# A change to a kernel

A Trainium2 kernel in raw Bass. Each change is traced through the code before it is run; then its result is given, and at the end why.

## The inputs

From the reference program:

~~~python
kernel_name = 'mk_conv_attn_hybrid_d2_conv_nchw128_r2_0a0b21'
~~~

The reference program's inputs, by name, type and shape:

~~~text
x: float32 [8, 64, 32, 32]
L0_conv_w_off1: float32 [18, 64, 3, 3]
L0_conv_b_off1: float32 [18]
L0_conv_w_dc1: float32 [64, 64, 3, 3]
L0_conv_g1: float32 [64]
L0_conv_beta1: float32 [64]
L0_conv_m1: float32 [64]
L0_conv_v1: float32 [64]
L0_conv_w_off2: float32 [18, 64, 3, 3]
L0_conv_b_off2: float32 [18]
L0_conv_w_dc2: float32 [64, 64, 3, 3]
L0_conv_g2: float32 [64]
L0_conv_beta2: float32 [64]
L0_conv_m2: float32 [64]
L0_conv_v2: float32 [64]
L1_attn_Wq: float32 [512, 64]
L1_attn_Wk: float32 [512, 64]
L1_attn_Wv: float32 [512, 64]
L1_attn_Wu: float32 [64, 512]
L1_attn_bu: float32 [64]
L1_ffn_gate_w: float32 [32, 64]
L1_ffn_gate_b: float32 [32]
L1_ffn_weight1: float32 [32, 65, 256]
L1_ffn_weight2: float32 [32, 257, 64]
~~~

## The kernel

This version passes the check below. Parts that the changes do not touch are left out, as marked.

~~~python
import concourse.bass as bass
from concourse import mybir
from contextlib import ExitStack
import numpy as np
F32 = mybir.dt.float32
F16 = mybir.dt.float16
BF16 = mybir.dt.bfloat16
I32 = mybir.dt.int32
U16 = mybir.dt.uint16
ALU = mybir.AluOpType
ACT = mybir.ActivationFunctionType
AX = mybir.AxisListType
NIMG, C, H, W = 8, 64, 32, 32
PAIRS = NIMG // 2
P = 128
PIX = H * W
TAPS = 9
NOFF = 2 * TAPS
PADR, PADC = 1, 1
HP, WP = H + 2 * PADR, W + 2 * PADC
BANK = 512
EPS_BN = 1e-5
REACHES = [2, 2]
NLOAD = 16 * 9
HALVES, HALF_ROWS = 2, H // 2
TILE_ROWS, TILE_COLS = 4, 8
TR, TC = H // TILE_ROWS, W // TILE_COLS
GUARD = 4
SLOTS, HY_SLOTS = 3, 3
IMAGES = [[0, 2, 1, 3], [5, 7, 4, 6]]
PARTS = 12
ROW_COORD, ROW_MOD, ROW_ONE, ROWS_OFF = 12, 13, 19, 20
OFF_HEAD, OFF_TAIL = 16, 160
MARGIN = 4
FIRST_BANK = 4
OUT_ROWS = 12
VERSIONS, NEAR_VERSIONS = 17, 15
COPIED_FROM, ADDED_FROM = 1, 2
def group_rows(g, axis):
    return slice(32 * (2 * g + axis), 32 * (2 * g + axis) + ROWS_OFF)
class Conv:
    pass
def coords(n):
    tile_row, tap = divmod(n, TAPS)
    return [("x", tap, tile_row), ("y", tap, tile_row)]
FIRST_WEIGHTED = [("w", ky, part, 0) for ky in range(3) for part in range(2)][0:5]
FIRST_COORDS = [("x", tap, -1) for tap in range(3)] + coords(0) + coords(1) + [("x", tap, -1) for tap in range(3, 6)]
AHEAD = 2
STEP_WEIGHTED = {0: (2, 1, 0), 4: (0, 0, 1), 5: (0, 1, 1), 6: (1, 0, 1), 7: (1, 1, 1), 8: (2, 0, 1)}
def step_items(tile_row, tap):
    items = coords(TAPS * tile_row + tap + AHEAD)
    if tap in STEP_WEIGHTED:
        ky, part, later = STEP_WEIGHTED[tap]
        items.append(("w", ky, part, tile_row + later))
    return items
BEFORE_LOOP = len(FIRST_WEIGHTED) + len(FIRST_COORDS)
PER_ROW = sum(len(step_items(0, tap)) for tap in range(TAPS))
ITEMS = FIRST_WEIGHTED + FIRST_COORDS + [
    item for tile_row in range(TR) for tap in range(TAPS) for item in step_items(tile_row, tap)]
EMPTIED_AT = {item: k + 1 for k, item in enumerate(ITEMS)}
assert PER_ROW % 2 == 0
def slot_banks(m, k):
    return m.ps[:, FIRST_BANK + 2 * (k % 2):FIRST_BANK + 2 * (k % 2) + 2, :]
def window(cv):
    return TILE_ROWS + 2 * cv.reach, TILE_COLS + 2 * cv.reach, 2 - cv.reach
def near_columns(cv, c, kx):
    _, cols, ahead = window(cv)
    at = TILE_COLS * c + ahead - 2 * kx
    first = max(at, 0)
    return first, min(at + cols, W) - first, first - at
def weighted_near(nc, m, cv, k, ky, part):
    for col in (2 * part, 2 * part + 1):
        for half in range(2):
            for g in range(2):
                image = IMAGES[g][2 * half]
                rows = slice(C * (image % 2), C * (image % 2) + C)
                last = nc.tensor.matmul(
                    m.ps[C * half:C * half + C, FIRST_BANK + 2 * (k % 2) + g, (col % 2) * 192:(col % 2) * 192 + 192],
                    m.stage[rows, col, 2 * g:2 * g + 2, :].rearrange("p a n -> p (a n)"),
                    cv.w_dc[rows, 3 * ky:3 * ky + 3, :], start=True, stop=True, skip_group_check=True)
    last.then_inc(cv.filled, 1)
def columns_near(nc, m, cv, k, tap, row, n):
    rows, cols, ahead = window(cv)
    kx = tap % 3
    for late in range(2):
        wide = 2 * cv.reach if late else TILE_COLS
        first = MARGIN + row * W + ahead - 2 * kx + TILE_COLS * late
        for g in range(2):
            part = group_rows(g, 1)
            src = m.near_off[part, tap, first:first + n * W].rearrange("p (r c w) -> p r c w", c=TC, w=TILE_COLS)
            dst = slot_banks(m, k)[:, g, 0:n * TC * cols].rearrange("p (r c w) -> p r c w", c=TC, w=cols)
            last = nc.tensor.matmul(dst[:, :, :, TILE_COLS * late:TILE_COLS * late + wide],
# ... lines 93 to 95 left out
def rows_near(nc, m, cv, k, tap):
    n = window(cv)[0]
    for g in range(2):
        part = group_rows(g, 0)
        last = nc.tensor.matmul(slot_banks(m, k)[:, g, 0:n * W], m.near_sel[part, tap // 3, :],
                                m.near_off[part, tap, MARGIN:MARGIN + n * W], start=True, stop=True,
                                skip_group_check=True)
    last.then_inc(cv.filled, 1)
def first_row(cv, tap):
    return window(cv)[2] - 2 * (tap // 3)
def s_rows(m, cv, n):
    rows, cols, _ = window(cv)
    return m.s[:, n % SLOTS, 0:rows * 2 * TC * cols].rearrange("p (r g n) -> p r g n", g=2, n=TC * cols)
def sampler_pe(nc, pe, m, cv):
    old = 2 * cv.reach
    for k, item in enumerate(FIRST_COORDS, len(FIRST_WEIGHTED)):
        kind, tap, tile_row = item
        pe.wait_ge(cv.emptied, k - 1)
        pe.wait_ge(cv.off_near, tap + 1)
        if kind == "y":
            rows_near(nc, m, cv, k, tap)
# ... lines 117 to 120 left out
    with pe.Fori(0, TR) as i:
        k = BEFORE_LOOP
        for t in range(TAPS):
            tap = (t + AHEAD) % TAPS
            pe.wait_ge(cv.emptied, i * PER_ROW + (k - 1))
            pe.wait_ge(cv.off_near, i * TAPS + (t + AHEAD + 1))
            columns_near(nc, m, cv, k, tap, old, TILE_ROWS)
            k += 1
# ... lines 129 to 136 left out
            n = window(cv)[0]
            r0 = TILE_ROWS + first_row(cv, t)
            pe.wait_ge(cv.s_ready, i * (2 * TAPS) + (2 * t + 2))
            for col in range(TC):
# ... lines 141 to 162 left out
def x_block(m, cv, tap, tile_row, first=0, n=TILE_ROWS):
    cols = TC * window(cv)[1]
    at = m.hx_near[:, tile_row % 2, tap, 0:TILE_ROWS * 2 * cols]
    return at.rearrange("p (r g n) -> p r g n", g=2, n=cols)[:, first:first + n, :, :]
def y_rows(m, cv, n):
    rows = window(cv)[0]
    return m.hy_near[:, n % HY_SLOTS, GUARD:GUARD + rows * 2 * W].rearrange("p (r g c) -> p r g c", g=2, c=W)
def weighted_act(nc, act, m, cv, k, ky, part):
    act.wait_ge(cv.filled, k + 1)
    nc.scalar.copy(m.yk[:, ky, :, 2 * part:2 * part + 2, :].rearrange("p g a n -> p g (a n)"),
                   slot_banks(m, k)[:, :, 0:384]).then_inc(cv.emptied, 1)
def columns_act(nc, act, m, cv, k, tap, tile_row):
    act.wait_ge(cv.filled, k + 1)
    n = 2 * cv.reach if tile_row < 0 else TILE_ROWS
    block = x_block(m, cv, tap, tile_row, TILE_ROWS - n, n).rearrange("p r g n -> p g r n")
    cols = TC * window(cv)[1]
    nc.scalar.activation(block, slot_banks(m, k)[:, :, 0:n * cols].rearrange("p g (r n) -> p g r n", n=cols), ACT.Abs
                         ).then_inc(cv.emptied, 1)
def rows_act(nc, act, m, cv, k, n):
    act.wait_ge(cv.filled, k + 1)
    if n >= HY_SLOTS:
        act.wait_ge(cv.s_ready, 2 * (n - HY_SLOTS) + 2)
    rows = window(cv)[0]
    nc.scalar.activation(y_rows(m, cv, n).rearrange("p r g c -> p g r c"),
                         slot_banks(m, k)[:, :, 0:rows * W].rearrange("p g (r c) -> p g r c", c=W), ACT.Abs,
                         bias=m.row_bias[:, n // TAPS:n // TAPS + 1]).then_inc(cv.emptied, 1)
def item_act(nc, act, m, cv, k):
    kind, a, b = ITEMS[k][0:3]
    if kind == "x":
        if b > 0:
            act.wait_ge(cv.s_ready, 2 * (TAPS * (b - 1) + a) + 2)
        columns_act(nc, act, m, cv, k, a, b)
    elif kind == "y":
        rows_act(nc, act, m, cv, k, TAPS * b + a)
    else:
        if ITEMS[k][3]:
            act.wait_ge(cv.sampled, TAPS * (ITEMS[k][3] - 1) + 3 * a + 3)
        weighted_act(nc, act, m, cv, k, a, b)
def out_rows(m, first, n):
    return m.ps[:, 0:PAIRS, first * W:(first + n) * W]
def sum_rows(m, first, n):
    return m.tokens[:, :, first * W:(first + n) * W]
def sampler_act(nc, act, m, cv):
    k = len(FIRST_WEIGHTED)
    for _ in FIRST_COORDS:
        item_act(nc, act, m, cv, k)
        k += 1
    for tile_row in range(TR):
        for t in range(TAPS):
            if t == 2 and tile_row >= 2:
                cv.rows_act(act, tile_row - 2)
            for kind, *_ in step_items(tile_row, t):
                if t == TAPS - 1 and kind == "w" and tile_row < TR - 1:
                    act.wait_ge(cv.sampled, TAPS * (tile_row + 1))
                    first, n = (TILE_ROWS, 2 * TILE_ROWS) if tile_row == 0 else (2 * TILE_ROWS, TILE_ROWS)
                    at = TILE_ROWS * (tile_row - 1) + first
                    nc.scalar.copy(sum_rows(m, at, n), out_rows(m, first, n)).then_inc(cv.copied, 1)
                item_act(nc, act, m, cv, k)
                k += 1
    cv.last_act(act)
def sampler_dve(nc, dve, m, cv):
    rows, cols, ahead = window(cv)
    old = 2 * cv.reach
    hat = (1.0, 1.0, ALU.min, ALU.subtract)
    def hats(n):
        tile_row, tap = divmod(n, TAPS)
        dve.wait_ge(cv.emptied, EMPTIED_AT["x", tap, tile_row])
        x = x_block(m, cv, tap, tile_row)
        nc.vector.tensor_scalar(x, x, *hat).then_inc(cv.hats, 1)
        dve.wait_ge(cv.emptied, EMPTIED_AT["y", tap, tile_row])
        y = y_rows(m, cv, n)
        nc.vector.tensor_scalar(y, y, *hat).then_inc(cv.hats, 1)
    def weights(n):
        tile_row, tap = divmod(n, TAPS)
        if n >= SLOTS:
            dve.wait_ge(cv.sampled, n - SLOTS + 1)
        dve.wait_ge(cv.hats, 5 if n == 0 else 6 + 2 * n + 2)
        for first, count, x in ((0, old, x_block(m, cv, tap, tile_row - 1, TILE_ROWS - old, old)),
                                (old, TILE_ROWS, x_block(m, cv, tap, tile_row))):
            y = m.hy_near[:, n % HY_SLOTS, GUARD + first * 2 * W + ahead - 2 * (tap % 3):]
            y = bass.AP(y.tensor, y.offset, [y.ap[0], [W, 2 * count], [TILE_COLS, TC], [1, cols]])
            dst = s_rows(m, cv, n)[:, first:first + count, :, :]
            nc.vector.tensor_tensor(dst.rearrange("p r g (a c) -> p (r g) a c", a=TC), y,
                                    x.rearrange("p r g (a c) -> p (r g) a c", a=TC), ALU.mult).then_inc(cv.s_ready, 1)
    nc.vector.tensor_copy(m.prime[:, 0:1], m.b_off[:, 0:1]).then_inc(cv.copied, COPIED_FROM)
    nc.vector.tensor_copy(m.prime[:, 1:2], m.b_off[:, 0:1]).then_inc(cv.added, ADDED_FROM)
    def first_hats(taps):
        for tap in taps:
            dve.wait_ge(cv.emptied, EMPTIED_AT["x", tap, -1])
            x = x_block(m, cv, tap, -1, TILE_ROWS - old, old)
            nc.vector.tensor_scalar(x, x, *hat).then_inc(cv.hats, 1)
    first_hats(range(3))
    hats(0)
    dve.wait_ge(cv.cleared, 1)
    for n in range(TR * TAPS):
        if n + 1 < TR * TAPS:
            hats(n + 1)
        if n == 0:
            first_hats(range(3, 6))
        if n % TAPS == 0 and n // TAPS >= 2:
            below = n // TAPS - 1
            dve.wait_ge(cv.sampled, n)
            dve.wait_ge(cv.copied, COPIED_FROM + below + 1)
            first = TILE_ROWS * (below - 1)
            nc.vector.tensor_tensor(sum_rows(m, first, 2 * TILE_ROWS), sum_rows(m, first, 2 * TILE_ROWS),
                                    out_rows(m, 0, 2 * TILE_ROWS), ALU.add).then_inc(cv.added, 1)
            cv.rows_dve(dve, below - 1)
        weights(n)
    dve.wait_ge(cv.sampled, TR * TAPS)
    dve.wait_ge(cv.copied, COPIED_FROM + TR - 1)
    first = TILE_ROWS * (TR - 2)
    for pr in range(PAIRS):
        part = m.tokens[:, pr, first * W:H * W]
        nc.vector.tensor_tensor(part, part, m.ps[:, pr, 0:2 * TILE_ROWS * W], ALU.add).then_inc(cv.added, 1)
    cv.last_dve(dve)
def sampler_pool(nc, pool, m, cv):
    rows = window(cv)[0]
    for half in range(HALVES):
        pool.wait_ge(cv.moved[half], MOVES)
    for n in range(TR * TAPS + AHEAD):
        tile_row, tap = divmod(n, TAPS)
        if tile_row:
            pool.wait_ge(cv.filled, EMPTIED_AT["y", tap, tile_row - 1])
        at = OFF_HEAD + tap * PIX + (TILE_ROWS * tile_row + first_row(cv, tap)) * W - MARGIN
        size = rows * W + 2 * MARGIN
        nc.gpsimd.tensor_copy(m.near_off[:, tap, 0:size], m.off_flat[:, at:at + size]).then_inc(cv.off_near, 1)
        if tap == AHEAD - 1 and tile_row:
            pool.wait_ge(cv.filled, EMPTIED_AT["w", 2, 1, tile_row - 1])
            stage_pool(nc, m, cv, min(tile_row, TR - 1))
def stage_pool(nc, m, cv, tile_row):
    for pr in range(PAIRS):
        src = cv.src[:, pr, :].rearrange("p (r c) -> p r c", c=WP)
        rows = src[:, PADR + TILE_ROWS * tile_row:PADR + TILE_ROWS * (tile_row + 1), PADC:PADC + W]
        nc.gpsimd.tensor_copy(m.stage[:, :, pr, :].rearrange("p a (r c) -> p a r c", c=TILE_COLS),
                              rows.rearrange("p r (a c) -> p a r c", c=TILE_COLS)).then_inc(cv.staged, 1)
ALL_SLOTS, RING = 2, 4
def weighted_all(nc, pe, m, cv, count, tile_row, part, ky):
    if count >= RING:
        pe.wait_ge(cv.all_emptied, count - RING + 2)
    for col in (2 * part, 2 * part + 1):
        for j in range(4):
            for g in range(2):
                image = IMAGES[g][j]
                rows = slice(C * (image % 2), C * (image % 2) + C)
                last = nc.tensor.matmul(
                    m.ps[32 * j:32 * j + 32, FIRST_BANK + (count + g) % RING, (col % 2) * 192:(col % 2) * 192 + 192],
                    m.tiled[rows, image // 2, tile_row, col, :], cv.w_dc[rows, 3 * ky:3 * ky + 3, :], start=True, stop=True, skip_group_check=True)
                if col % 2 and j == 3:
                    last.then_inc(cv.all_filled, 1)
def columns_all(nc, pe, m, cv, count, h, tap, col):
    pe.wait_ge(cv.all_emptied, count - RING + 2)
    for g in range(2):
        rows = group_rows(g, 1)
        nc.tensor.matmul(m.ps[:, FIRST_BANK + (count + g) % RING, :],
                         m.sel[rows, (TILE_COLS * col - 2 * (tap % 3) + 4) // 2, :],
                         m.off[rows, tap, HALF_ROWS * W * h:HALF_ROWS * W * (h + 1)],
                         start=True, stop=True, skip_group_check=True).then_inc(cv.all_filled, 1)
def rows_all(nc, pe, m, cv, count, h, tap, tile_row):
    pe.wait_ge(cv.all_emptied, count - RING + 2)
    for g in range(2):
        rows = group_rows(g, 0)
        nc.tensor.matmul(m.ps[:, FIRST_BANK + (count + g) % RING, :],
                         m.sel[rows, (TILE_ROWS * tile_row - 2 * (tap // 3) + 4) // 2, :],
                         m.off[rows, tap, HALF_ROWS * W * h:HALF_ROWS * W * (h + 1)],
                         start=True, stop=True, skip_group_check=True).then_inc(cv.all_filled, 1)
def clear_out(nc, pe, m, cv, h):
    for bank in range(PAIRS):
        if h:
            pe.wait_ge(cv.finished, bank + 1)
        nc.tensor.matmul(m.ps[:, bank, :], m.zeros[:, 0:P], m.zeros[:, :], start=True, stop=True,
                         skip_group_check=True)
def ring_bank(m, count):
    return m.ps[:, FIRST_BANK + count % RING, :]
def all_pe(nc, pe, m, cv):
    count, n = 0, 0
    pe.wait_ge(cv.tiled, TILED)
    pe.wait_ge(cv.emptied, len(FIRST_WEIGHTED))
    for half in range(HALVES):
        pe.wait_ge(cv.moved[half], MOVES)
    for h in range(HALVES):
        clear_out(nc, pe, m, cv, h)
        for tap in range(TAPS):
# ... lines 345 to 367 left out
def all_act(nc, act, m, cv):
    count, n = 0, 0
    for h in range(HALVES):
        for tap in range(TAPS):
            if tap % 3 == 0:
# ... lines 373 to 399 left out
def all_dve(nc, dve, m, cv):
    count, n, made = 0, 0, 0
    for h in range(HALVES):
        for tap in range(TAPS):
            if tap % 3 == 0:
# ... lines 405 to 435 left out
    for half in range(HALVES):
# ... lines 437 to 453 left out
def offsets_act(nc, act, m, cv):
    for bank in range(4):
        act.wait_ge(cv.off_in_psum, bank // 2 + 1)
        nc.scalar.activation(m.off32[:, bank, :], m.ps[:, bank, :], ACT.Identity,
                             bias=m.b_off[:, cv.k:cv.k + 1]).then_inc(cv.off_ready, 1)
        nc.scalar.activation(m.parts[:, bank, 0, :], m.ps[:, bank, :], ACT.Identity,
                             bias=m.b_off[:, cv.k:cv.k + 1]).then_inc(cv.off_ready, 1)
    for k in range(len(FIRST_WEIGHTED)):
        item_act(nc, act, m, cv, k)
def offsets_dve(nc, dve, m, cv):
    for bank in range(4):
# ... lines 465 to 468 left out
        if bank == 3:
            dve.wait_ge(cv.max_ready, 4)
            nc.vector.tensor_reduce(m.abs_max[:, 4:5], m.abs_max[:, 0:4], AX.X, ALU.max).then_inc(cv.max_ready, 1)
        dve.wait_ge(cv.off_ready, 2 * bank + 2)
        dve.wait_ge(cv.max_ready, bank + 1)
# ... lines 474 to 479 left out
TILED = HALVES * PAIRS * TC
def tiles_pool(nc, pool, m, cv):
    for h in range(HALVES):
        for pr in range(PAIRS):
            src = cv.src[:, pr, :].rearrange("p (r c) -> p r c", c=WP)
            for col in range(TC):
                part = src[:, PADR + HALF_ROWS * h:PADR + HALF_ROWS * (h + 1),
                           PADC + TILE_COLS * col:PADC + TILE_COLS * (col + 1)]
                nc.gpsimd.tensor_copy(m.tiled[:, pr, TR // 2 * h:TR // 2 * (h + 1), col, :].rearrange(
                    "p a (r c) -> p a r c", c=TILE_COLS), part.rearrange("p (a r) c -> p a r c", r=TILE_ROWS)
                    ).then_inc(cv.tiled, 1)
def offsets_sp(nc, sp, m, cv):
    for half in range(HALVES):
        for g in range(2):
            sp.wait_ge(cv.split, 3 * (2 * half + g + 1))
            for j in range(4):
                sp.dma_start(cv.scratch[half, g, :, j, :, :].rearrange("k t n -> t k n"),
                             m.parts[32 * j:32 * j + NOFF, 2 * half + g, :, :]).then_inc(cv.bounced[half][g], 16)
        for g in range(2):
            sp.wait_ge(cv.bounced[half][g], 64)
            for axis in range(2):
                r = 32 * (2 * g + axis)
                sp.dma_start(m.off[r:r + PARTS, :, half * BANK:(half + 1) * BANK],
                             cv.scratch[half, g, :, :, TAPS * axis:TAPS * (axis + 1), :].rearrange("k j t n -> (k j) t n")
                             ).then_inc(cv.moved[half], 16)
MOVES = 4 * 16
CONV1_LOADS = 16 * 10
HEADS, WINDOW, TQ = 8, 32, 32
HG = 2
H4 = HEADS // HG
KEYS = TQ + WINDOW
TILES = P // TQ
BLOCKS = PIX // P
EPS_LN = 1e-5
STATS = 2 * PIX // P
MASK_SCALE, MASKED = 32768.0, -65504.0
# ... lines 516 to 543 left out
    def square(pr):
        act.wait_ge(ln.centred, pr + 1)
        if pr >= 2:
            act.wait_ge(ln.squares_summed, pr - 1)
        nc.scalar.activation(ln.square[:, pr % 2, :, :], ln.xt[pr], ACT.Square).then_inc(ln.squared, 1)
# ... lines 549 to 565 left out
def norm_dve(nc, dve, m, ln):
    def over_channels(stat):
        return stat.rearrange("p (b a) -> p b a", a=2).unsqueeze(3).to_broadcast([P, PIX // P, 2, C])
    def centre(pr):
        turned = m.ps[:, 4 * (pr % 2):4 * (pr % 2) + 2, :].rearrange("p a n -> p (a n)").rearrange(
            "p (b a c) -> p b a c", a=2, c=C)
        dve.wait_ge(ln.turned, pr + 1)
        nc.vector.tensor_reduce(ln.mean[:, pr, :].rearrange("p (b a) -> p b a", a=2), turned, AX.X, ALU.add
                                ).then_inc(ln.summed, 1)
        dve.wait_ge(ln.summed, pr + 1)
        nc.vector.tensor_scalar(ln.mean[:, pr, :], ln.mean[:, pr, :], 1.0 / C, None, ALU.mult
                                ).then_inc(ln.mean_ready, 1)
        dve.wait_ge(ln.mean_ready, pr + 1)
        nc.vector.tensor_tensor(ln.xt[pr].rearrange("p b (a c) -> p b a c", a=2), turned,
                                over_channels(ln.mean[:, pr, :]), ALU.subtract).then_inc(ln.centred, 1)
    def variance(pr):
        dve.wait_ge(ln.squared, pr + 1)
        nc.vector.tensor_reduce(ln.squares[:, pr, :].rearrange("p (b a) -> p b a", a=2),
                                ln.square[:, pr % 2, :, :].rearrange("p b (a c) -> p b a c", a=2), AX.X, ALU.add
                                ).then_inc(ln.squares_summed, 1)
    def invert(pr):
        dve.wait_ge(ln.std_ready, pr + 1)
        nc.vector.reciprocal(ln.rstd[:, pr, :], ln.rstd[:, pr, :]).then_inc(ln.rstd_ready, 1)
# ... lines 589 to 595 left out
    invert(PAIRS - 1)
def norm_pool(nc, pool, m, ln):
    for pr in range(PAIRS):
        pool.wait_ge(ln.rstd_ready, pr + 1)
        x = ln.xt[pr].rearrange("p b (a c) -> p b a c", a=2)
        nc.gpsimd.tensor_tensor(x, x, ln.rstd[:, pr, :].rearrange("p (b a) -> p b a", a=2).unsqueeze(3).to_broadcast(
            [P, PIX // P, 2, C]), ALU.mult).then_inc(ln.scaled, 1)
TURN_AHEAD, SCORES_AHEAD, QUERIES_AHEAD = 1, 2, 3
ALL_BLOCKS = PAIRS * BLOCKS
def attention_pe(nc, pe, m, at):
    def queries(i, b, hg):
        if b:
            pe.wait_ge(at.g_ready, (i * BLOCKS + b - 1) * 2 + hg + 1)
        first = WINDOW + b % BLOCKS * P
        for h in range(H4):
            last = nc.tensor.matmul(m.ps[:, hg, h * P:(h + 1) * P], at.a_heads[:, hg * H4 + h, :],
                                    at.xh[:, bass.ds(i + b // BLOCKS, 1), first:first + P], start=True, stop=True)
        last.then_inc(at.g_in_psum, 1)
# ... lines 614 to 628 left out
    def turn_keys(i, b):
        if b:
            pe.wait_ge(at.xw_ready, (i * BLOCKS + b) * 2)
        pe.wait_ge(at.windows_ready, i * BLOCKS + b + 1)
        for j in range(TILES):
            last = nc.tensor.transpose(m.ps[:, 5, j * P:(j + 1) * P], at.windows[:, b % 4, j, :], m.identity[:, :])
        last.then_inc(at.xw_in_psum, 1)
    def turn_probs(i, b, image):
        if image == 0:
            pe.wait_ge(at.probs_ready, i * BLOCKS + b + 1)
        if b or image:
            pe.wait_ge(at.pt_ready, (i * BLOCKS + b) * 2 + image)
        for j in range(TILES):
            last = nc.tensor.transpose(m.ps[:, 4, j * P:(j + 1) * P], at.p[:, b % 2, image, j * P:(j + 1) * P],
                                       m.identity[:, :])
        last.then_inc(at.pt_in_psum, 1)
    def values(i, b, image):
        pe.wait_ge(at.pt_ready, (i * BLOCKS + b) * 2 + image + 1)
        if image == 0:
            pe.wait_ge(at.xw_ready, (i * BLOCKS + b) * 2 + 2)
        pe.wait_ge(at.z_ready, (i * BLOCKS + b) * 2 + image + 1)
        for j in range(TILES):
            last = nc.tensor.matmul(m.ps[:, 6, j * P:(j + 1) * P], at.xw[:, b % 2, image, j, :],
                                    at.pt[:, image, j * P:(j + 1) * P], start=True, stop=True)
        last.then_inc(at.z_in_psum, 1)
    def project_values(i, b):
        pe.wait_ge(at.z_ready, (i * BLOCKS + b) * 2 + 3)
        pe.wait_ge(at.added, i * BLOCKS + b + 1)
        z = at.z[:, :, :].rearrange("p a (j h q) -> p a h j q", j=TILES, h=H4)
        for h in range(H4):
            for image in range(2):
                last = nc.tensor.matmul(m.ps[C * image:C * image + C, 7, (b % 2) * P:(b % 2 + 1) * P],
                                        at.b_heads[:, h, :], z[:, image, h, :, :], start=(h == 0), stop=(h == H4 - 1),
                                        skip_group_check=True)
        last.then_inc(at.projected, 1)
# ... lines 664 to 690 left out
    def queries(i, b, hg):
        if b >= 2:
            act.wait_ge(at.scores_in_psum, i * BLOCKS + b - 1)
        act.wait_ge(at.g_in_psum, (i * BLOCKS + b) * 2 + hg + 1)
        nc.scalar.copy(at.g[:, b % 2, hg, :, :].rearrange("p j (h q) -> p h j q", h=H4),
                       m.ps[:, hg, :].rearrange("p (h j q) -> p h j q", h=H4, j=TILES)).then_inc(at.g_ready, 1)
    def exponentials(i, b):
        act.wait_ge(at.shifted, i * BLOCKS + b + 1)
        nc.scalar.activation(at.p[:, b % 2, :, :], at.p[:, b % 2, :, :], ACT.Exp).then_inc(at.exp_ready, 1)
    def probs(i, b, image):
        if b:
            act.wait_ge(at.z_in_psum, (i * BLOCKS + b - 1) * 2 + image + 1)
        act.wait_ge(at.pt_in_psum, (i * BLOCKS + b) * 2 + image + 1)
        nc.scalar.copy(at.pt[:, image, :], m.ps[:, 4, :]).then_inc(at.pt_ready, 1)
    def values(i, b, image):
        if image == 0:
            act.wait_ge(at.projected, i * BLOCKS + b + 1)
        act.wait_ge(at.z_in_psum, (i * BLOCKS + b) * 2 + image + 1)
        nc.scalar.copy(at.z[:, image, :], m.ps[:, 6, :]).then_inc(at.z_ready, 1)
# ... lines 710 to 728 left out
def attention_dve(nc, dve, m, at):
    bank = m.ps[:, 2:4, :].rearrange("p a n -> p (a n)").rearrange("p (g a k) -> p a g k", a=2, k=KEYS)
    def block(b):
        return at.p[:, b % 2, :, :].rearrange("p a (g k) -> p a g k", k=KEYS)
    def less_max(i, b):
        st = at.stats[:, b % 2, :, :, :]
        dve.wait_ge(at.scores_in_psum, i * BLOCKS + b + 1)
        if b >= 2:
            dve.wait_ge(at.pt_in_psum, (i * BLOCKS + b - 1) * 2)
        nc.vector.tensor_reduce(st[:, 0, :, :], bank, AX.X, ALU.max).then_inc(at.max_ready, 1)
        dve.wait_ge(at.max_ready, i * BLOCKS + b + 1)
        nc.vector.tensor_tensor(block(b), bank, st[:, 0, :, :].unsqueeze(3).to_broadcast([P, 2, TILES * HG, KEYS]),
                                ALU.subtract).then_inc(at.shifted, 1)
    def sums(i, b):
        st = at.stats[:, b % 2, :, :, :]
        dve.wait_ge(at.exp_ready, i * BLOCKS + b + 1)
        nc.vector.tensor_reduce(st[:, 1, :, :], block(b), AX.X, ALU.add).then_inc(at.sum_ready, 1)
        dve.wait_ge(at.sum_ready, i * BLOCKS + b + 1)
        nc.vector.reciprocal(st[:, 2, :, :], st[:, 1, :, :]).then_inc(at.rsum_ready, 1)
    def keys(i, b):
        dve.wait_ge(at.xw_in_psum, i * BLOCKS + b + 1)
        if b:
            dve.wait_ge(at.projected, i * BLOCKS + b)
        for hg in range(HG):
            rows = slice(KEYS * hg, KEYS * hg + KEYS)
            nc.vector.tensor_copy(at.xw[rows, b % 2, :, :, hg * C:(hg + 1) * C].rearrange("p a j c -> p j a c"),
                                  m.ps[rows, 5, :].rearrange("p (j a c) -> p j a c", j=TILES, a=2)
                                  ).then_inc(at.xw_ready, 1)
    def join(i, b):
        dve.wait_ge(at.projected, i * BLOCKS + b + 2)
        tok = m.tokens[:, bass.ds(i, 1), b * P:(b + 1) * P].rearrange("p a n -> p (a n)")
        nc.vector.scalar_tensor_tensor(tok, m.ps[:, 7, (b % 2) * P:(b % 2 + 1) * P], m.bu[:, 0:1], tok,
                                       ALU.add, ALU.add).then_inc(at.added, 1)
# ... lines 762 to 769 left out
    with dve.Fori(0, PAIRS) as i:
        for b in range(BLOCKS):
# ... lines 772 to 774 left out
            join(i, b)
def attention_pool(nc, pool, m, at):
    def windows(b):
        if b >= 4:
            pool.wait_ge(at.xw_in_psum, b - 3)
        if b % BLOCKS == 0 and b < ALL_BLOCKS:
            pool.wait_ge(at.ln.normed, b // BLOCKS + 1)
        first = at.xh[:, b // BLOCKS, b % BLOCKS * P:b % BLOCKS * P + KEYS]
        nc.gpsimd.tensor_copy(at.windows[:, b % 4, :, :].rearrange("p j (a k) -> p j a k", a=2),
                              bass.AP(first.tensor, first.offset, [first.ap[0], [TQ, TILES], [0, 2], [1, KEYS]])
                              ).then_inc(at.windows_ready, 1)
        if b >= 2:
            pool.wait_ge(at.scores_in_psum, b - 1)
        nc.gpsimd.tensor_tensor(at.pair_windows[:, b % 2, :, :, :],
                                bass.AP(first.tensor, first.offset, [first.ap[0], [TQ, TILES], [0, 2], [1, KEYS]]),
                                m.image_of[:, :].unsqueeze(1).unsqueeze(3).to_broadcast([P, TILES, 2, KEYS]),
                                ALU.mult).then_inc(at.pair_windows_ready, 1)
    def probs(b):
        p = at.p[:, b % 2, :, :].rearrange("p a (g k) -> p (a g) k", k=KEYS)
        pool.wait_ge(at.rsum_ready, b + 1)
        scale = at.stats[:, b % 2, 2, :, :].rearrange("p a g -> p (a g)")
        nc.gpsimd.tensor_tensor(p, p, scale.unsqueeze(2).to_broadcast([P, 2 * TILES * HG, KEYS]),
                                ALU.mult).then_inc(at.probs_ready, 1)
# ... lines 798 to 803 left out
EXPERTS, TOPK, HID = 32, 8, 256
GROUPS = NIMG * EXPERTS // P
PER_GROUP = NIMG // GROUPS
CHUNKS = PIX // P
MH = HID // P
HIDDEN_TURNED = [2, 3, 6, 7]
POOLED, POOLED_TURNED, ANSWER, ANSWERS = 2, 3, 0, 3
HIDDEN_BANKS, ANSWER_TURNED = [0, 1, 4, 5], [4, 5]
SIDE, ROWS = 4, 32
def experts_pe(nc, pe, m, ex):
    def logits(group):
        pe.wait_ge(ex.ln.normed, 2 * group + 2)
        pe.wait_ge(ex.ln.centred, 3 + group)
        for half in range(2):
            for pr in (2 * group, 2 * group + 1):
                last = nc.tensor.matmul(m.ps[2 * EXPERTS * (pr % 2):2 * EXPERTS * (pr % 2 + 1), 4 * group + half, :],
                                        m.w_gate[:, :], ex.ln.xh[pr][:, half * BANK:(half + 1) * BANK],
                                        start=True, stop=True)
        last.then_inc(ex.logits_in_psum, 1)
# ... lines 823 to 882 left out
    for pr in range(PAIRS):
        if pr >= 2:
            pe.wait_ge(ex.joined, 2 * (pr - 1))
        for half in range(2):
            for image in range(2):
                b = 2 * pr + image
                rows = slice(EXPERTS * (b % PER_GROUP), EXPERTS * (b % PER_GROUP + 1))
                last = nc.tensor.matmul(m.ps[C * image:C * image + C, 4 + 2 * (pr % 2) + half, :],
                                        ex.answers[rows, b // PER_GROUP, :],
                                        ex.pick[rows, b // PER_GROUP, half * BANK:(half + 1) * BANK],
                                        start=True, stop=True, skip_group_check=True)
            last.then_inc(ex.spread, 1)
def experts_act(nc, act, m, ex):
    def logits(g):
        act.wait_ge(ex.logits_in_psum, g + 1)
        for half in range(2):
            nc.scalar.activation(ex.pick[:, g, half * BANK:(half + 1) * BANK], m.ps[:, 4 * g + half, :],
                                 ACT.Identity, bias=m.b_gate[:, 0:1]).then_inc(ex.logits_ready, 1)
    def exponentials(g):
        act.wait_ge(ex.gate_max, g + 1)
        nc.scalar.activation(ex.pick[:, g, :], ex.pick[:, g, :], ACT.Exp, bias=ex.neg_max[:, g:g + 1],
                             accum_out=ex.gate_sum[:, g:g + 1]).then_inc(ex.gate_exp, 1)
# ... lines 905 to 920 left out
def experts_dve(nc, dve, m, ex):
    norm_dve(nc, dve, m, ex.ln)
    for g in range(GROUPS):
        dve.wait_ge(ex.logits_ready, 2 * g + 2)
        nc.vector.max(ex.top[:, g, 0, :], ex.pick[:, g, :]).then_inc(ex.top_steps, 1)
        dve.wait_ge(ex.top_steps, g + 1)
        nc.vector.tensor_scalar(ex.neg_max[:, g:g + 1], ex.top[:, g, 0, 0:1], -1.0, None, ALU.mult
                                ).then_inc(ex.gate_max, 1)
        dve.wait_ge(ex.gate_exp, g + 1)
        nc.vector.max(ex.top[:, g, 1, :], ex.pick[:, g, :]).then_inc(ex.pick_steps, 1)
        nc.vector.reciprocal(ex.gate_rsum[:, g:g + 1], ex.gate_sum[:, g:g + 1]).then_inc(ex.rsum_ready, 1)
        dve.wait_ge(ex.pick_steps, 3 * g + 1)
# ... lines 933 to 959 left out
    for pr in range(PAIRS):
        for half in range(2):
            cols = slice(half * BANK, (half + 1) * BANK)
            dve.wait_ge(ex.spread, 2 * pr + half + 1)
            nc.vector.tensor_tensor(m.tokens[:, pr, cols], m.tokens[:, pr, cols],
                                    m.ps[:, 4 + 2 * (pr % 2) + half, :], ALU.add).then_inc(ex.joined, 1)
class Memory:
    pass
def program(nc, a, out):
    ctx = ExitStack()
    with ctx:
        def sb(name, shape, dt=F32):
            return ctx.enter_context(nc.sbuf_tensor(name, shape, dt))
        def sem(name):
            return ctx.enter_context(nc.semaphore(name))
        m = Memory()
        m.ps = ctx.enter_context(nc.psum_tensor("banks", [P, 8, BANK], F32))
# ... lines 977 to 980 left out
        m.zeros = sb("zeros", [P, BANK], F16)
        hy_buffer = sb("hy", [P, 2 * 2 * (PIX + 2 * GUARD)])
        m.hy = hy_buffer[:, :].rearrange("p (s g n) -> p s g n", s=2, g=2)
        hy_room = BANK + 2 * GUARD
# ... lines 985 to 988 left out
        m.yk = y_buffer[:, 0:4608].rearrange("p (k g c n) -> p k g c n", k=3, g=2, c=TC)
        m.hx_near = y_buffer[:, 4608:4608 + 2 * TAPS * 384].rearrange("p (s t n) -> p s t n", s=2, t=TAPS)
        m.stage = sb("stage", [P, TC, PAIRS, TILE_ROWS * TILE_COLS])
        m.near_off = sb("near_off", [P, TAPS, 3 * MARGIN + 8 * W], BF16)
        s_buffer = sb("s", [P, 3072])
        m.s = s_buffer[:, 0:SLOTS * 768].rearrange("p (s n) -> p s n", s=SLOTS)
        m.s_all = s_buffer[:, 0:ALL_SLOTS * 2 * BANK].rearrange("p (s g n) -> p s g n", s=ALL_SLOTS, g=2)
        m.tokens = sb("tokens", [P, PAIRS, PIX])
        bn = sb("bn", [P, 2, 4])
        bn_inv = sb("bn_inv", [P, 2])
        bn_shift = sb("bn_shift", [P, 2])
        bn_tmp = sb("bn_tmp", [P, 4])
        m.abs_max = sb("abs_max", [P, PAIRS + 1])
        m.off32 = hy_buffer[:, 0:4 * BANK].rearrange("p (b n) -> p b n", b=4)
        m.parts = m.tokens[:, 0:3, :].rearrange("p a n -> p (a n)").bitcast(BF16).rearrange(
            "p (b k n) -> p b k n", b=4, k=3)
        far = sb("far", [1, 6])
        far_flag = sb("far_flag", [1, 2], I32)
        m.b_off = sb("b_off", [P, 2])
        m.row_bias = sb("row_bias", [P, TR + 1])
        m.prime = sb("prime", [P, 2])
        eps_bn = sb("eps_bn", [P, 1])
        loaded = sem("loaded")
        prepared = sem("prepared")
        bn_sqrt = sem("bn_sqrt")
        bn_steps = sem("bn_steps")
        bn_ready = sem("bn_ready")
        off_cleared = sem("off_cleared")
        convs, places = [], []
        off_buffer = sb("off", [P, OFF_HEAD + TAPS * PIX + OFF_TAIL], BF16)
        m.off_flat = off_buffer[:, :]
        m.off = off_buffer[:, OFF_HEAD:OFF_HEAD + TAPS * PIX].rearrange("p (t n) -> p t n", t=TAPS)
        m.convs = convs
        m.x_loaded = [sem(f"x_loaded{i}") for i in range(PAIRS)]
        m.conv1_loaded, w_off_loaded = sem("conv1_loaded"), sem("w_off_loaded")
        for k in range(2):
            cv = Conv()
            cv.k = k
            cv.reach = REACHES[k]
            cv.w_dc_loaded = [(m.conv1_loaded, CONV1_LOADS), (loaded, NLOAD)][k]
            spare = k * ((PAIRS + 1) * (WINDOW + PIX) - PAIRS * HP * WP)
            place = sb(f"src{k}", [P, PAIRS * HP * WP + spare])
            places.append(place)
            cv.src = place[:, 0:PAIRS * HP * WP].rearrange("p (i n) -> p i n", i=PAIRS)
            cv.w_off = sb(f"w_off{k}", [P, TAPS, NOFF])
            cv.w_dc = sb(f"w_dc{k}", [P, TAPS, C])
            cv.off_in_psum = sem(f"c{k}_off_in_psum")
            cv.max_ready = sem(f"c{k}_max_ready")
            cv.max_turned = sem(f"c{k}_max_turned")
            cv.max_steps = sem(f"c{k}_max_steps")
            cv.flag_ready = sem(f"c{k}_flag_ready")
            cv.off_ready = sem(f"c{k}_off_ready")
            cv.split = sem(f"c{k}_split")
            cv.bounced = [[sem(f"c{k}_bounced{h}{g}") for g in range(2)] for h in range(HALVES)]
            cv.moved = [sem(f"c{k}_moved{h}") for h in range(HALVES)]
            cv.scratch = nc.dram_tensor(f"offsets{k}_dram", (HALVES, 2, 3, 4, NOFF, BANK), BF16, kind="Internal").ap()
            cv.tiled = sem(f"c{k}_tiled")
            cv.staged = sem(f"c{k}_staged")
            cv.off_near = sem(f"c{k}_off_near")
            cv.cleared = sem(f"c{k}_cleared")
            cv.filled = sem(f"c{k}_filled")
# ... lines 1050 to 1060 left out
        def finish0_act(act, h, strips_done):
            act.wait_ge(convs[0].sampled, strips_done)
            for pr in range(PAIRS):
                dst = convs[1].src[:, pr, :].rearrange("p (r c) -> p r c", c=WP)
                nc.scalar.activation(dst[:, PADR + HALF_ROWS * h:PADR + HALF_ROWS * (h + 1), PADC:PADC + W],
                                     m.ps[:, pr, :].rearrange("p (r c) -> p r c", c=W), ACT.Relu,
                                     bias=bn_shift[:, 0:1], scale=bn_inv[:, 0:1]
                                     ).then_inc([convs[0].finished, convs[0].done][h], 1)
        def finish0_dve(dve, h, strips_done):
            pass
        def finish1_dve(dve, h, strips_done):
            dve.wait_ge(convs[1].sampled, strips_done)
            for pr in range(PAIRS):
                src = convs[0].src[:, pr, :].rearrange("p (r c) -> p r c", c=WP)
                nc.vector.scalar_tensor_tensor(
                    m.tokens[:, pr, BANK * h:BANK * (h + 1)].rearrange("p (r c) -> p r c", c=W),
                    m.ps[:, pr, :].rearrange("p (r c) -> p r c", c=W), bn_inv[:, 1:2],
                    src[:, PADR + HALF_ROWS * h:PADR + HALF_ROWS * (h + 1), PADC:PADC + W],
                    ALU.mult, ALU.add).then_inc([convs[1].finished, convs[1].done][h], 1)
        def finish1_act(act, h, strips_done):
            for pr in range(PAIRS):
                act.wait_ge([convs[1].finished, convs[1].done][h], pr + 1)
                tok = m.tokens[:, pr, BANK * h:BANK * (h + 1)]
                nc.scalar.activation(tok, tok, ACT.Relu, bias=bn_shift[:, 1:2]
                                     ).then_inc([convs[1].copied, at.ln.tokens_ready][h], 1)
        def image_rows(buffer, first, n):
            rows = buffer[:, :, :].rearrange("p i (r c) -> p i r c", c=WP)
            return rows[:, :, PADR + first:PADR + first + n, PADC:PADC + W]
        def summed(first, n):
            return m.tokens[:, :, first * W:(first + n) * W].rearrange("p i (r c) -> p i r c", c=W)
        def rows0_act(act, tile_row):
            act.wait_ge(convs[0].added, ADDED_FROM + tile_row + 1)
            first = TILE_ROWS * tile_row
            nc.scalar.activation(image_rows(convs[1].src, first, TILE_ROWS), summed(first, TILE_ROWS), ACT.Relu,
                                 bias=bn_shift[:, 0:1], scale=bn_inv[:, 0:1])
        def last0_act(act):
            first = TILE_ROWS * (TR - 2)
            for pr in range(PAIRS):
                act.wait_ge(convs[0].added, ADDED_FROM + TR - 2 + pr + 1)
                nc.scalar.activation(image_rows(convs[1].src, first, 2 * TILE_ROWS)[:, pr, :, :],
                                     summed(first, 2 * TILE_ROWS)[:, pr, :, :], ACT.Relu,
                                     bias=bn_shift[:, 0:1], scale=bn_inv[:, 0:1]).then_inc(convs[0].done, 1)
        def rows1_dve(dve, tile_row):
            dve.wait_ge(convs[1].added, ADDED_FROM + tile_row + 1)
            first = TILE_ROWS * tile_row
            for pr in range(PAIRS):
                part = summed(first, TILE_ROWS)[:, pr, :, :]
                nc.vector.scalar_tensor_tensor(part, part, bn_inv[:, 1:2],
                                               image_rows(convs[0].src, first, TILE_ROWS)[:, pr, :, :],
                                               ALU.mult, ALU.add).then_inc(convs[1].finished, 1)
        def rows1_act(act, tile_row):
            act.wait_ge(convs[1].finished, PAIRS * (tile_row + 1))
            tok = summed(TILE_ROWS * tile_row, TILE_ROWS)
            nc.scalar.activation(tok, tok, ACT.Relu, bias=bn_shift[:, 1:2])
        def last1_dve(dve):
            first = TILE_ROWS * (TR - 2)
            for pr in range(PAIRS):
                dve.wait_ge(convs[1].added, ADDED_FROM + TR - 2 + pr + 1)
                part = summed(first, 2 * TILE_ROWS)[:, pr, :, :]
                nc.vector.scalar_tensor_tensor(part, part, bn_inv[:, 1:2],
                                               image_rows(convs[0].src, first, 2 * TILE_ROWS)[:, pr, :, :],
                                               ALU.mult, ALU.add).then_inc(convs[1].done, 1)
        def last1_act(act):
            first = TILE_ROWS * (TR - 2)
            for pr in range(PAIRS):
                act.wait_ge(convs[1].done, pr + 1)
                tok = summed(first, 2 * TILE_ROWS)[:, pr, :, :]
                nc.scalar.activation(tok, tok, ACT.Relu, bias=bn_shift[:, 1:2]).then_inc(at.ln.tokens_ready, 1)
# ... lines 1129 to 1134 left out
        at = Attention()
# ... lines 1136 to 1140 left out
        at.xh = src1[:, :].rearrange("p (i n) -> p i n", i=PAIRS + 1)
        at.windows = src0[:, 0:2048].rearrange("p (s j n) -> p s j n", s=4, j=TILES)
        at.pair_windows = src0[:, 2048:3072].rearrange("p (s j a k) -> p s j a k", s=2, j=TILES, a=2)
        at.g = hx_all[:, 0:2048].rearrange("p (s g j n) -> p s g j n", s=2, g=HG, j=TILES)
        at.p = hx_all[:, 2048:4096].rearrange("p (s a n) -> p s a n", s=2, a=2)
        at.pt = hx_all[:, 4096:5120].rearrange("p (a n) -> p a n", a=2)
        at.xw = hat_all[:, 0:2048].rearrange("p (s a j n) -> p s a j n", s=2, a=2, j=TILES)
        at.z = hat_all[:, 2048:3072].rearrange("p (a n) -> p a n", a=2)
        at.a_heads = s_all[:, 0:1024].rearrange("p (h n) -> p h n", h=HEADS)
        at.b_heads = y_all[:, 8192:8448].rearrange("p (h n) -> p h n", h=H4)
        at.stats = sb("stats", [P, 2, 3, 2, TILES * HG])
        at.mark = sb("mark", [P, 3])
        at.ln, ex = LayerNorm(), Experts()
        ex.ln = LayerNorm()
        at.ln.xh = [at.xh[:, pr, WINDOW:WINDOW + PIX] for pr in range(PAIRS)]
        at.ln.xt = [hx_all[:, 2048 + pr * PIX:2048 + (pr + 1) * PIX].rearrange("p (b n) -> p b n", n=P)
                    for pr in range(PAIRS)]
# ... lines 1158 to 1178 left out
        at.g_in_psum = sem("at_g_in_psum")
        at.g_ready = sem("at_g_ready")
        at.xw_in_psum = sem("at_xw_in_psum")
        at.xw_ready = sem("at_xw_ready")
        at.scores_in_psum = sem("at_scores_in_psum")
        at.shifted = sem("at_shifted")
        at.probs_ready = sem("at_probs_ready")
        at.pt_in_psum = sem("at_pt_in_psum")
        at.pt_ready = sem("at_pt_ready")
        at.z_in_psum = sem("at_z_in_psum")
        at.z_ready = sem("at_z_ready")
        at.projected = sem("at_projected")
        at.added = sem("at_added")
        at.windows_ready = sem("at_windows_ready")
        at.pair_windows_ready = sem("at_pair_windows_ready")
        at.exp_ready = sem("at_exp_ready")
        at.max_ready = sem("at_max_ready")
        at.sum_ready = sem("at_sum_ready")
        at.rsum_ready = sem("at_rsum_ready")
# ... lines 1198 to 1257 left out
        for rg in range(4):
            conv1_loads.append((m.sel[32 * rg:32 * rg + ROWS_OFF, :, :], a["sel"][rg]))
            conv1_loads.append((off_buffer.bitcast(U16)[32 * rg + ROW_COORD:32 * rg + ROW_ONE + 1, OFF_HEAD:OFF_HEAD + TAPS * PIX], a["places"][rg]))
        loads = [(m.identity[:, :], a["identity"]),
                 (convs[1].w_off[:, :, :], a["w_off2"]), (convs[1].w_dc[:, :, :], a["w_dc2"]),
# ... lines 1263 to 1267 left out
        def _(sp):
# ... lines 1269 to 1274 left out
            for i in range(2, PAIRS):
                sp.dma_start(convs[0].src[:, i, :], a["x"][:, i, :]).then_inc(m.x_loaded[i], 16)
            sp.wait_ge(off_cleared, 1)
            for dst, src in conv1_loads:
                sp.dma_start(dst, src).then_inc(m.conv1_loaded, 16)
# ... lines 1280 to 1282 left out
                offsets_sp(nc, sp, m, cv)
            sp.wait_ge(convs[1].done, PAIRS)
            sp.wait_ge(at.ln.tokens_ready, PAIRS)
            sp.dma_start(w_attn, a["w_attn"]).then_inc(heads_loaded, 16)
            sp.wait_ge(heads_in_psum, 2)
            sp.dma_start(ex.w1[0:C + 1, :, :], a["w1"]).then_inc(ex.w_loaded, 16)
            for k in range(MH):
                sp.dma_start(ex.w2[k], a["w2"][:, k, :, :]).then_inc(ex.w_loaded, 16)
            sp.dma_start(ex.w2_bias, a["w2_bias"]).then_inc(ex.w_loaded, 16)
            for i in range(PAIRS):
                sp.wait_ge(ex.joined, 2 * i + 2)
                sp.dma_start(out[i], m.tokens[:, i, :]).then_inc(out_done, 16)
            sp.wait_ge(out_done, 16 * PAIRS)
        @block.gpsimd
        def _(pool):
            nc.gpsimd.memset(eps_bn[:, :], EPS_BN).then_inc(prepared, 1)
            nc.gpsimd.memset(m.zeros[:, :], 0.0).then_inc(prepared, 1)
            nc.gpsimd.memset(m.eps_ln[:, :], EPS_LN).then_inc(prepared, 1)
            nc.gpsimd.memset(hy_buffer[:, :], 0.0).then_inc(prepared, 1)
            nc.gpsimd.memset(places[1][:, :], 0.0).then_inc(prepared, 1)
            for cv in convs:
                if cv.k == 0:
                    for pr in range(PAIRS):
                        pool.wait_ge(m.x_loaded[pr], 16)
                else:
                    pool.wait_ge(convs[0].done, PAIRS)
                nc.gpsimd.memset(m.hx_near[:, 1, 6:TAPS, :], 0.0).then_inc(cv.cleared, 1)
                stage_pool(nc, m, cv, 0)
                pool.wait_ge(cv.flag_ready, 1)
                flag = nc.gpsimd.value_load(far_flag[0:1, cv.k:cv.k + 1], min_val=0, max_val=1)
                with pool.If(flag == 0):
                    sampler_pool(nc, pool, m, cv)
                with pool.Else():
                    tiles_pool(nc, pool, m, cv)
            pool.wait_ge(convs[1].done, PAIRS)
            nc.gpsimd.memset(hat_all[:, 0:2048], 0.0).then_inc(cleared, 1)
            for i in range(PAIRS):
                nc.gpsimd.memset(at.xh[:, i, 0:WINDOW], 0.0).then_inc(cleared, 1)
            nc.gpsimd.memset(at.xh[:, PAIRS, :], 0.0).then_inc(cleared, 1)
            pool.wait_ge(cleared, 2 + PAIRS)
            norm_pool(nc, pool, m, at.ln)
            attention_pool(nc, pool, m, at)
            pool.wait_ge(at.added, 2 + ALL_BLOCKS)
            norm_pool(nc, pool, m, ex.ln)
            pool.wait_ge(ex.ln.scaled, PAIRS)
            nc.gpsimd.memset(ex.pooled[0:C, :, :], 0.0).then_inc(ex.pooled_set, 1)
            nc.gpsimd.memset(ex.pooled[C:C + 1, :, :], 1.0).then_inc(ex.pooled_set, 1)
        @block.scalar
        def _(act):
            act.wait_ge(w_off_loaded, 64)
            act.wait_ge(prepared, 1)
            for k in range(2):
                nc.scalar.activation(bn_tmp[:, k:k + 1], bn[:, k, 3:4], ACT.Sqrt, bias=eps_bn[:, 0:1]
                                     ).then_inc(bn_sqrt, 1)
            act.wait_ge(prepared, 5)
# ... lines 1338 to 1346 left out
            def head_products():
                act.wait_ge(heads_cleared, 1)
                act.wait_ge(heads_in_psum, 2)
                for image in range(2):
                    rows = slice(C * image, C * image + C)
                    nc.scalar.activation(at.a_heads[rows, :, rows],
                                         m.ps[rows, 6, :].rearrange("p (h n) -> p h n", h=HEADS),
                                         ACT.Copy, scale=1.0 / 8.0).then_inc(heads_ready, 1)
                nc.scalar.copy(at.b_heads[:, :, :], m.ps[:, 7, 0:H4 * C].rearrange("p (h n) -> p h n", h=H4)
                               ).then_inc(heads_ready, 1)
# ... lines 1357 to 1360 left out
        def _(dve):
            nc.vector.memset(off_buffer[:, :], 0.0).then_inc(off_cleared, 1)
            dve.wait_ge(bn_sqrt, 2)
            nc.vector.reciprocal(bn_tmp[:, 2:4], bn_tmp[:, 0:2]).then_inc(bn_steps, 1)
# ... lines 1365 to 1371 left out
            for cv in convs:
                offsets_dve(nc, dve, m, cv)
                dve.wait_ge(cv.max_turned, 1)
                nc.vector.tensor_reduce(far[0:1, cv.k:cv.k + 1], m.ps[0:1, 0, 0:P], AX.X, ALU.max
                                        ).then_inc(cv.max_steps, 1)
                dve.wait_ge(cv.max_steps, 1)
# ... lines 1378 to 1394 left out
        def _(pe):
# ... lines 1396 to 1400 left out
            for cv in convs:
# ... lines 1402 to 1405 left out
                nc.tensor.transpose(m.ps[0:1, 0, 0:P], m.abs_max[:, 4:5], m.identity[:, :]).then_inc(cv.max_turned, 1)
                pe.wait_ge(cv.moved[0], MOVES)
                pe.wait_ge(cv.flag_ready, 1)
                flag = nc.tensor.value_load(far_flag[0:1, cv.k:cv.k + 1], min_val=0, max_val=1)
# ... lines 1410 to 1433 left out
def constants():
# ... lines 1435 to 1438 left out
    for axis in range(2):
        at = [pixel // TILE_COLS, pixel % TILE_COLS][axis]
        for version in range(VERSIONS):
            for row in range(PARTS):
                sel[axis::2, row, version] = np.arange(P) // 32 == row % 4
            sel[axis::2, ROW_COORD, version] = 1
            sel[axis::2, ROW_ONE, version] = -2 - (2 * version - 4) - at
# ... lines 1446 to 1465 left out
    c["row_bias"] = np.tile(-TILE_ROWS * np.arange(TR + 1, dtype=f32), (P, 1))
# ... lines 1467 to 1470 left out
    c["mask"] = np.tile(np.where((kk > qq) & (kk <= qq + WINDOW), 0.0, MASKED), (1, TILES * HG)).astype(f16)
    return c
def layout(v):
# ... lines 1474 to 1485 left out
    d["bn"] = np.stack([np.stack([np.tile(v[f"L0_conv_{n}{k}"], 2) for n in ("g", "beta", "m", "v")], 1)
# ... lines 1487 to 1490 left out
    d["bu"] = np.tile(v["L1_attn_bu"], 2)[:, None]
# ... lines 1492 to 1496 left out
    d["b_gate"] = np.tile(v["L1_ffn_gate_b"], PER_GROUP)[:, None]
# ... lines 1498 to 1500 left out
    d["w2_bias"] = np.tile(w2[:, HID], (PER_GROUP, 1))
    return d
def kernel(**inputs):
# ... lines 1504 to 1510 left out
    for name, x in {**layout(given), **constants()}.items():
        x = _np.ascontiguousarray(x)
        arrays[f"in_{name}_dram"] = x
        aps[name] = nc.dram_tensor(f"in_{name}_dram", x.shape, _mybir.dt.from_np(x.dtype), kind="ExternalInput").ap()
    out = nc.dram_tensor("out_dram", (PAIRS, P, PIX), F32, kind="ExternalOutput").ap()
# ... lines 1516 to 1519 left out
~~~

## The check

Each version is built for the chip and then run in the instruction-level simulator with its race detector on. The run must end, and the outputs must be finite and agree with the reference within bounds. A version can fail by a data race, a semaphore race, a deadlock, NaN or inf, wrong values, a read of memory that it has not written, or a refusal by the build. The simulator fills memory that was never written with NaN and refuses most reads of bytes that still belong to an earlier tile.

## Change 1, to the kernel above

~~~diff
--- before.py
+++ after.py
@@ -277,15 +277,21 @@
     cv.last_dve(dve)
 def sampler_pool(nc, pool, m, cv):
     rows = window(cv)[0]
-    for half in range(HALVES):
-        pool.wait_ge(cv.moved[half], MOVES)
+    moved = 0
     for n in range(TR * TAPS + AHEAD):
         tile_row, tap = divmod(n, TAPS)
         if tile_row:
             pool.wait_ge(cv.filled, EMPTIED_AT["y", tap, tile_row - 1])
-        at = OFF_HEAD + tap * PIX + (TILE_ROWS * tile_row + first_row(cv, tap)) * W - MARGIN
+        row = TILE_ROWS * tile_row + first_row(cv, tap)
+        first = row * W - MARGIN
+        left_out = max(-first, 0)
+        if moved == 0 or moved == 1 and row + rows >= HALF_ROWS:
+            pool.wait_ge(cv.moved[moved], MOVES)
+            moved += 1
+        at = OFF_HEAD + tap * PIX + first
         size = rows * W + 2 * MARGIN
-        nc.gpsimd.tensor_copy(m.near_off[:, tap, 0:size], m.off_flat[:, at:at + size]).then_inc(cv.off_near, 1)
+        nc.gpsimd.tensor_copy(m.near_off[:, tap, left_out:size], m.off_flat[:, at + left_out:at + size]
+                              ).then_inc(cv.off_near, 1)
         if tap == AHEAD - 1 and tile_row:
             pool.wait_ge(cv.filled, EMPTIED_AT["w", 2, 1, tile_row - 1])
             stage_pool(nc, m, cv, min(tile_row, TR - 1))
@@ -1307,6 +1313,9 @@
                 else:
                     pool.wait_ge(convs[0].done, PAIRS)
                 nc.gpsimd.memset(m.hx_near[:, 1, 6:TAPS, :], 0.0).then_inc(cv.cleared, 1)
+                if cv.k == 0:
+                    nc.gpsimd.memset(m.near_off[:, :, :], 0.0).then_inc(off_cleared, 1)
+                    pool.wait_ge(off_cleared, 2)
                 stage_pool(nc, m, cv, 0)
                 pool.wait_ge(cv.flag_ready, 1)
                 flag = nc.gpsimd.value_load(far_flag[0:1, cv.k:cv.k + 1], min_val=0, max_val=1)
~~~

### Trace

**Step 1. Hunks.**
- `sampler_pool`: the two up-front waits on `cv.moved[0]` and `cv.moved[1]` go. `moved[0]` is waited at n=0, and `moved[1]` at the first n with `row + rows >= 16`.
- The same loop now skips the first `left_out` elements of both source and destination, so `near_off[:, tap, 0:left_out]` keeps older bytes.
- Pool body, first conv: a memset of `m.near_off` that adds 1 to `off_cleared`, then `pool.wait_ge(off_cleared, 2)`.

**Step 2. Indices.** With reach 2, rows=8, ahead=0 and size=8*32+8=264, inside the 268 elements. `first_row` is 0, -2, -4 for taps 0-2, 3-5, 6-8.
- n=0: row 0, first=-4, left_out=4, at=12, so the source begins at 16.
- n=3: row -2, first=-68, left_out=68.
- n=6: row -4, first=-132, left_out=132.
- n=15 (tile_row 1, tap 6): row 0, left_out=4.
- n=72, 73: row 32, left_out 0. The source ends inside the next taps, as before.

Every slice is positive and in bounds.

**Step 3. Does a copy read second-half pixels early?** A copy ends at pixel (row+rows)*32+4 of its tap. The largest row+rows before n=18 is 12 (tile_row 1, taps 0-2), ending at 388, below 512. At n=18 (tile_row 2, tap 0) row+rows=16, and `moved[1]` is waited there. `left_out` removes the reach into the previous tap's last rows, which are second-half pixels. `moved` ends at 2 and the `and` then stops evaluating, so no index 2 occurs. The source reads are covered.

**Step 4. Are the skipped destination bytes defined?** In conv 0 they are zero from the memset, and the copies of those taps follow it behind the wait of 2. In conv 1 they hold zero or finite bf16 copies from conv 0. They feed rows above the image or columns left of it. For tile_row 0, `out_rows` is copied from row 4, so rows 0-3 are dropped, and `near_columns` clips at 0. For taps 6-8 the old x block is `hx_near[:, 1, 6:TAPS]`, cleared, and multiplied by a finite y. No NaN arises here.

**Step 5. Operand legality.** The memset is a GpSimd write to an SBUF bf16 tile and the copies stay in SBUF. Legal.

**Step 6. The semaphore `off_cleared`.** Its former increment is the first Vector instruction:
`nc.vector.memset(off_buffer[:, :], 0.0).then_inc(off_cleared, 1)`.
Its printed waiter is on SP:
`sp.wait_ge(off_cleared, 1)`, followed by `for dst, src in conv1_loads: sp.dma_start(dst, src)`.
Those loads include rows `ROW_COORD` to `ROW_ONE` of `off_buffer`, which the Vector memset also writes.

Now Pool adds 1 as well. Is the Pool increment ordered after the Vector one, or after SP's wait? Before it Pool runs five memsets, waits `m.x_loaded[pr]` at 16 for pr 0-3, runs the `hx_near` memset, then the `near_off` memset. SP issues `x_loaded[2]` and `[3]` before `sp.wait_ge(off_cleared, 1)`, so Pool needs neither that wait to have passed nor anything printed from Vector. `wait_ge(off_cleared, 2)` stands after the increment and orders only Pool's later work.

SP's value 1 can therefore be met by Vector's increment or by Pool's. Met by Pool's, it says nothing about `off_buffer`. The Trainium skill's architecture page says the engines run in parallel with their own streams and synchronize only through semaphores, so Vector's early position in its own queue gives no order. This is a wait that two unordered increments can meet. The lines before SP's wait (1269 to 1274) are left out, but nothing printed closes it.

**Step 7. What else did waiting for `moved[1]` protect?** `m.parts` is a view of `m.tokens[:, 0:3, :]`: four banks of 1536 bf16, which is 768 fp32 each. Bank 2 is fp32 1536..2303. SP's half-1 bounce reads banks 2 and 3, and `moved[1]` comes after both `bounced[1]` waits.

The first Scalar write into tokens is at tile_row 0, t=8: `sum_rows(m, 0, 8)`, columns 0..255 of every pair. For pair 2 that is fp32 2048..2303, inside bank 2. The Scalar copy waits `cv.sampled` >= 9. The PE at i=0, t=8 waits `off_near` >= 11, so Pool has reached n=10. `moved[1]` is first waited at n=18, which needs `off_near` 19 to be visible downstream.

Formerly the path was bounced[1], moved[1], off_near, sampled, copy. Now the copy depends only on `moved[0]`. The PE entry wait printed is `pe.wait_ge(cv.moved[0], MOVES)`. `sampler_pe` lines 117 to 120 and PE lines 1410 to 1433 are left out and might hold another wait; none is printed. Thus a second fault is likely: a write into `tokens` unordered with a DMA read of `parts`. In time the bounce should usually be over after nine taps, but that is not an order.

**Step 8. Deadlock?** `off_cleared` reaches 2 from Vector's first instruction and Pool's own memset. `moved[1]` needs only SP and the split, not Pool's copies. No cycle.

**Step 9. `near_off` memset neighbours.** `stage_pool` touches other buffers. The PE reads `near_off` only after `off_near` >= 1, behind the memset. Conv 1 has no memset and its Pool waits `convs[0].done`. Closed.

**Step 10. Weighing.** Step 6 is met first, at the start of the program, with both increments and the wait printed, and it is unordered on every schedule. Step 7's overlap comes later and rests partly on unseen lines. The forecast is a semaphore race on `off_cleared` at SP's wait for 1, with the `parts`/`tokens` data race as the alternative.

Verdict before the run: it fails with a semaphore race (chance of passing: 6 in 100).

### Result

The version failed with a semaphore race.

~~~text
SemaphoreRace: Pool (I-173) increments semaphore 105:off_cleared from 1 to 2 and is not ordered after SP (I-61)'s wait for it >= 1, which can be met by DVE (I-9827) (incremented it to 1) and also by this update: on hardware the wait may pass after either.
~~~

## Trying a fix

Step 6 found it: SP (I-61) waits for 1 and can be met by DVE (I-9827) or by Pool (I-173), whose increment to 2 is unordered. Pool must follow the Vector increment. Step 7's `tokens` overlap likewise needs Scalar to wait on `moved[1]`.

~~~diff
--- before.py
+++ after.py
@@ -215,4 +215,5 @@
                 if t == TAPS - 1 and kind == "w" and tile_row < TR - 1:
                     act.wait_ge(cv.sampled, TAPS * (tile_row + 1))
+                    act.wait_ge(cv.moved[1], MOVES)
                     first, n = (TILE_ROWS, 2 * TILE_ROWS) if tile_row == 0 else (2 * TILE_ROWS, TILE_ROWS)
                     at = TILE_ROWS * (tile_row - 1) + first
@@ -1315,4 +1316,5 @@
                 nc.gpsimd.memset(m.hx_near[:, 1, 6:TAPS, :], 0.0).then_inc(cv.cleared, 1)
                 if cv.k == 0:
+                    pool.wait_ge(off_cleared, 1)
                     nc.gpsimd.memset(m.near_off[:, :, :], 0.0).then_inc(off_cleared, 1)
                     pool.wait_ge(off_cleared, 2)
~~~

Pool's increment now follows the Vector increment that SP's wait counts, so it cannot meet that wait in its place. Scalar's copy into `tokens` now follows the half-1 bounces. Neither wait needs later Pool or Scalar work, so no cycle appears, and no semaphore is added. The remaining risk is another buffer that the early `moved[1]` wait protected. Chance of passing: 84 in 100.

The patched version passed the check.

The run confirms that the semaphore race is gone; the patched version was not run on a chip. The patch cures the fault and keeps Pool's later wait on `moved[1]`. It gives up the overlap of the `near_off` memset with Vector's memset. Scalar's wait is also slightly wider than the bounce reads need, and repeats for later tile rows. No run tested that hunk alone, and the try's word "needs" for it is stronger than the printed lines show: the left-out PE lines may already hold a wait on `moved[1]`.

## Why change 1 failed

The rule comes from the message: an increment that a `>=` wait did not count, and that could also meet it, must be ordered after that wait, or after the increments that the wait counted. Before the change `off_cleared` had one printed incrementer, so SP's wait for 1 could mean only Vector's memset.

A data race is likely behind it. A write must be ordered after each DMA read of the same bytes. The early wait on `moved[1]` used to carry that order from the half-1 bounces down to Scalar's first `sum_rows` copy.

On a chip, Pool's increment coming first would let the loads land while Vector is still zeroing `off_buffer`, and coordinate rows could be lost. The Vector page gives memset one cycle per element, so 9392 elements take about 9.8 µs, not negligible beside Pool's earlier memsets and load waits. Whether the order ever flips is not run.

The trace in hindsight. Step 6 decided it: it named both increments, SP's wait for 1 and the missing order. One statement in step 7 is inexact: the copy at tile_row 0, t=8 is not the first Scalar write into `tokens`, because `offsets_act` already writes `m.parts`, a view of `tokens`. It is the first one printed after the bounce's own data is written, so the argument stands.

Step 7's numbers recount: bank 2 of `m.parts` is fp32 1536 to 2303 of `tokens`, pair 2's first copy writes 2048 to 2303, and that copy needs only `off_near` 11, while `moved[1]` is first waited at n=18. The failing run stopped before testing it. In the patched version Scalar waits `moved[1]` before that copy, which closes the overlap whatever the left-out PE lines hold. The passing run agrees with step 7 but does not prove that the race existed.

To carry over. When a change adds an increment to an existing semaphore, list every wait on it and check that the new increment is ordered after each wait that does not count it, or after the increments which that wait counts. When a wait is moved later, check also which buffer reuse it protected through a chain of semaphores.
